# A change to a kernel

A Trainium2 kernel in raw Bass. Each change is traced through the code before it is run; then its result is given, and at the end why.

## The inputs

The reference program's inputs, by name, type and shape:

~~~text
L0_attn_x: float32 [2, 1024, 256]
L0_attn_norm_w: float32 [256]
L0_attn_norm_b: float32 [256]
L0_attn_x_proj_w: float32 [256, 256]
L0_attn_dt_proj_w: float32 [256, 128]
L0_attn_dt_proj_b: float32 [256]
L0_attn_A_log: float32 [256, 64]
L0_attn_D_param: float32 [256]
L0_attn_out_proj_w: float32 [256, 256]
L0_ffn_gate_w: float32 [64, 256]
L0_ffn_gate_bias: float32 [64]
L0_ffn_w_up_shared: float32 [256, 512]
L0_ffn_w_down_shared: float32 [512, 256]
L0_ffn_w1_experts: float32 [64, 256, 128]
L0_ffn_w2_experts: float32 [64, 128, 256]
~~~

## The kernel

This version passes the check below. Parts that the changes do not touch are left out, as marked.

~~~python
import numpy as np
import concourse.bass as bass
from concourse import mybir
from contextlib import ExitStack
P = 128
T = 2048
NBATCH = 2
L = T // NBATCH
D = 256
N = 64
RANK = 128
PERIOD = 64
EXPERTS, TOPK, GROUPS, TOPG = 64, 6, 8, 4
INTER, SHARED = 128, 512
SCALE = 2.5
EPS = 1e-5
BIG = 1e30
TT = T // P
BLK = 8
CH = D // BLK
PAIRS = CH // 2
SL = NBATCH * PAIRS
GRP = 8
NFILL = 4
PRE = 1
NPRE = PRE * SL
MPI = 12
MBUF = 3
NPAIR = MPI * (BLK - PRE)
NMT = 2 * NPAIR
NXT = NMT + 4
DLEAD, GLEAD = 3, 3
assert NMT >= (T * TOPK + EXPERTS * (P - 1)) // P
PARTS = 3
PLOAD = 16 * (2 * PARTS + 1)
RING = 12
def state_space_and_experts(nc, x, xprojT, dtT, vecs, A_l, outT, gateT, gbias, w_up, w_down, w_exp, out):
    f32, bf16 = mybir.dt.float32, mybir.dt.bfloat16
    i32, u32 = mybir.dt.int32, mybir.dt.uint32
    ALU, ACT, AX = mybir.AluOpType, mybir.ActivationFunctionType, mybir.AxisListType
    ctx = ExitStack()
    with ctx:
        def sb(name, shape, dt=f32):
            return ctx.enter_context(nc.sbuf_tensor(name, shape, dt))
        def sem(name):
            return ctx.enter_context(nc.semaphore(name))
        parts_d = nc.dram_tensor("parts_d", (2, PARTS, D + CH, T), bf16, kind="Internal").ap()
        xg_d = nc.dram_tensor("xg_d", (NXT * P, D), f32, kind="Internal").ap()
        yg_d = nc.dram_tensor("yg_d", (NMT * P, D), f32, kind="Internal").ap()
        ys_d = nc.dram_tensor("ys_d", (D, NBATCH, L), f32, kind="Internal").ap()
        map_d = nc.dram_tensor("map_d", (2 * P, 1), u32, kind="Internal").ap()
        X = sb("X", [P, TT, D])
        AD = X[:, :, :].rearrange("p (a b) d -> p a (b d)", a=4)
        XN = sb("XN", [P, TT, D])
        xnT = sb("xnT", [P, 2, T])
        vec = sb("vec", [P, 2, 4])
        wn = sb("wn", [P, TT, TOPK])
# ... lines 58 to 63 left out
        CB = sb("CB", [P, NBATCH, PERIOD, 32])
        H = sb("H", [P, 2 * GRP, L])
        U = sb("U", [P, 4, L])
        GS = sb("GS", [P, 2, L])
        PD = sb("PD", [PARTS * CH, NBATCH, L], bf16)
        PG = sb("PG", [PARTS * CH, NBATCH, L], bf16)
        sel = sb("sel", [PARTS * CH, PAIRS, P], bf16)
        YS = sb("YS", [P, 2, 512])
        XG = sb("XG", [P, MBUF, 2, D])
        WE = sb("WE", [P, MBUF, 2, 2 * INTER + D])
        W1 = WE[:, :, :, 0:2 * INTER].rearrange("p a u (k i) -> p a u k i", k=2)
        W2 = WE[:, :, :, 2 * INTER:]
        XT = sb("XT", [P, 2, 2, P])
        RL = sb("RL", [P, 2, P])
        AS = sb("AS", [P, 2, P])
        YO = sb("YO", [P, 2, 2, D])
        ps = ctx.enter_context(nc.psum_tensor("ps", [P, 8, 512], f32))
        xn2T = H[:, 0:4, :].rearrange("p (h b) t -> p h (b t)", h=2)
        dpre = H[:, 4:6, :].rearrange("p b t -> p (b t)")
        Wproj = H[:, 6, 0:768].rearrange("p (k m) -> p k m", k=2)
        Wdt = H[:, 6, 768:1024]
        Wgate = U[:, 3, 0:128].rearrange("p (k m) -> p k m", k=2)
        z_t = H[:, 7, :]
        e_t = H[:, 8, :]
        l_t = H[:, 9, :]
# ... lines 89 to 101 left out
        OH = H[:, 4:10, :]
# ... lines 103 to 122 left out
        x_again = sem("x_again")
# ... lines 124 to 157 left out
        g_bcast = sem("g_bcast")
        a_ready = sem("a_ready")
        g_dve = sem("g_dve")
# ... lines 161 to 163 left out
        scan_done = sem("scan_done")
        y_filled = sem("y_filled")
# ... lines 166 to 172 left out
        moe_out = sem("moe_out")
# ... lines 174 to 177 left out
        up_sq = sem("up_sq")
        fin_mm = sem("fin_mm")
        fin_free = sem("fin_free")
        comb = sem("comb")
        out_ready = sem("out_ready")
        out_stored = sem("out_stored")
        s_parts = [sem(f"parts_loaded{b}") for b in range(2)]
        s_ys = [sem(f"y_stored{b}") for b in range(2)]
        s_mx = [sem(f"moe_loaded{b}") for b in range(MBUF)]
        s_mo = [sem(f"moe_stored{b}") for b in range(2)]
        s_yT = sem("yT_loaded")
        s_g = [sem(f"rows_gathered{b}") for b in range(RING)]
        s_os = [sem(f"out_stored{b}") for b in range(2)]
        def row(n):
            return H[:, 8 + (n % RING) // 4, (n % 4) * D:(n % 4 + 1) * D]
        def at_least_0(value):
            return max(value, 0) if isinstance(value, int) else value
        def early(it, c):
            return isinstance(it, int) and it * SL + c < NPRE
        def by_vector(it, c):
            return it * SL + c if early(it, c) else NPRE + (it - PRE) * (SL // 2) + c // 2
        def by_gpsimd(it, c):
            return 0 if early(it, c) else (it - PRE) * (SL // 2) + (c + 1) // 2
        def on_gpsimd(it, c):
            return not early(it, c) and c % 2 == 0
        block = ctx.enter_context(nc.Block())
        JOBS = ([("xnT", q, "act") for q in range(8)] + [("xn2T", q, "dve") for q in range(8)]
                + [("logit", q, "act") for q in range(2)] + [("B", q, "dve") for q in range(4)]
                + [("dpre", q, "act") for q in range(4)] + [("dt", q, "dve") for q in range(8)]
                + [("C", q, "dve") for q in range(2)]
                + [("prefix", q, "dve") for q in range(4)])
        JN = {(k, q): n for n, (k, q, _) in enumerate(JOBS)}
        STORED = [0, 6, 12, 24]
        def evac_no(n):
            return sum(1 for _, _, c in JOBS[:n + 1] if c == JOBS[n][2])
        @block.sync
        def _(sp):
            xv = x.rearrange("(k p) d -> p k d", p=P)
            for c in range(4):
                sp.dma_start(X[:, 4 * c:4 * c + 4, :], xv[:, 4 * c:4 * c + 4, :]).then_inc(x_in, 16)
            sp.dma_start(vec[:, :, :], vecs).then_inc(w_in, 16)
            sp.dma_start(Wgate, gateT).then_inc(w_in, 16)
# ... lines 220 to 240 left out
            def load_parts(block_no, b):
                sp.dma_start(Acur[:, b, :], Aneg[:, bass.ds(block_no * PAIRS, PAIRS)]).then_inc(s_parts[b], 16)
                for kind, dst in ((0, PD), (1, PG)):
                    for a in range(PARTS):
                        sp.dma_start(dst[a * CH:(a + 1) * CH, b, :],
                                     parts_d[kind, a, bass.ds(block_no * CH, CH), b * L:(b + 1) * L])\
                            .then_inc(s_parts[b], 16)
# ... lines 248 to 256 left out
            sp.wait_ge(map_loaded, 16)
            def load_expert(m, par):
                sp.dma_start(XG[:, par, :, :],
                             xg_d[bass.ds(m * 2 * P, 2 * P), :].rearrange("(u p) d -> p u d", p=P))\
                    .then_inc(s_mx[par], 16)
                for u in range(2):
                    e = sp.value_load(emap[0:1, bass.ds(m * 2 + u, 1)], min_val=0, max_val=EXPERTS - 1)
                    sp.dma_start(WE[:, par, u, :],
                                 w_exp[bass.ds(e, 1)].rearrange("e p n -> (e p) n")).then_inc(s_mx[par], 16)
            def store_fill(F, blk, s, f):
                G = F // NFILL if isinstance(F, int) else None
                par = f % 2
                sp.wait_ge(y_evac, F + 1)
                b, half = (s // PAIRS), (s // GRP) % 2
                for d2 in range(2):
                    dst = ys_d.rearrange("(k w g q) b (f j x) -> k w b f q j g x", k=BLK, w=2, q=2, f=NFILL, j=4)
                    dst = dst[bass.ds(blk, 1), half, b, f, d2].rearrange("k j g x -> (k j) g x")
                    src = YS[d2:96 + d2 + 1:32, par, :].rearrange("j (g x) -> j g x", g=GRP)
                    sp.dma_start(dst, src).then_inc(s_ys[par], 16)
            def body(it, moe):
                for s in range(SL):
                    if s % PAIRS == 0:
                        sp.wait_ge(scan_done, it * SL + s)
                        load_parts(it + s // PAIRS, 1 - s // PAIRS)
                    j = s // 2
                    if moe and s % 2 == 0 and j < MPI:
                        m = (it - PRE) * MPI + j
                        sp.wait_ge(moe_L2, m + 1)
                        load_expert(m + 2, (j + 2) % MBUF)
                    if s % 2 == 1:
                        f = (s % GRP) // 2
                        F = (it * 4 + s // GRP - 1) * NFILL + f
                        if not (isinstance(F, int) and F < 0):
                            ps_, pblk = ((s - GRP), it) if s >= GRP else (s - GRP + SL, it - 1)
                            store_fill(F, pblk, ps_, f)
                    if moe and s % 2 == 1 and 1 <= j <= MPI:
                        sp.wait_ge(moe_out, (it - PRE) * MPI + j + 1)
                        sp.dma_start(yg_d[bass.ds(((it - PRE) * MPI + j - 1) * 2 * P, 2 * P), :]
                                     .rearrange("(u p) d -> p u d", p=P),
                                     YO[:, (j - 1) % 2, :, :]).then_inc(s_mo[(j - 1) % 2], 16)
            for it in range(PRE):
                body(it, False)
            sp.wait_ge(scattered, 16 * TT * TOPK)
            for m in range(MBUF - 1):
                load_expert(m, m)
            with sp.Fori(PRE, BLK) as it:
                body(it, True)
            for f in range(NFILL):
                store_fill((BLK * 4 - 1) * NFILL + f, BLK - 1, SL - GRP, f)
            sp.wait_ge(scan_done, BLK * SL)
            sp.wait_ge(gs_ready, by_gpsimd(BLK, GLEAD))
            sp.wait_ge(u_pool, by_gpsimd(BLK, GLEAD - 1) + 2)
            sp.wait_ge(g_dve, by_vector(BLK, GLEAD))
            sp.dma_start(X[:, :, :], xv).then_inc(x_again, 16)
            sp.dma_start(wup, w_up.rearrange("(k p) m -> p k m", p=P)).then_inc(wend_in, 16)
            sp.dma_start(wdn, w_down.rearrange("(k p) m -> p k m", p=P)).then_inc(wend_in, 16)
            sp.dma_start(wo, outT).then_inc(wend_in, 16)
            for par in range(2):
                sp.wait_ge(s_ys[par], 2 * 16 * (BLK * 4 * NFILL // 2))
            for h in range(2):
                sp.dma_start(H[:, 4 + 2 * h:6 + 2 * h, :],
                             ys_d[h * P:(h + 1) * P, :, :]).then_inc(s_yT, 16)
            for k in range(TT):
                sp.wait_ge(out_ready, k + 1)
                sp.dma_start(out[k * P:(k + 1) * P, :], YO[:, k % 2, 0, :]).then_inc(s_os[k % 2], 16)
            for par in range(2):
                sp.wait_ge(s_os[par], 16 * TT // 2)
                sp.wait_ge(s_mo[par], 16 * (NPAIR // 2 + 1))
            for par in range(MBUF):
                sp.wait_ge(s_mx[par], 48 * len(range(par, NPAIR + MBUF - 1, MBUF)))
            sp.wait_ge(s_parts[0], PLOAD * (BLK + 1))
        @block.gpsimd
        def _(pool):
            nc.gpsimd.memset(CB[:, :, :, :], 0.0).then_inc(zero_set, 1)
            nc.gpsimd.memset(ident[:, :], 0.0).then_inc(pchain, 1)
            nc.gpsimd.memset(sel[:, :, :], 0.0).then_inc(pchain, 1)
            pool.wait_ge(pchain, 1)
            nc.gpsimd.affine_select(out=ident[:, :], in_=ident[:, :], compare_op=ALU.not_equal, fill=1.0,
                                    base=0, pattern=[[-1, P]], channel_multiplier=1).then_inc(consts, 1)
            pool.wait_ge(pchain, 2)
            for a in range(PARTS):
                pool.wait_ge(consts, a + 1)
                v = sel[a * CH:(a + 1) * CH, :, :].rearrange("p j (h n) -> p j h n", h=2)
                nc.gpsimd.affine_select(out=v, in_=v, compare_op=ALU.not_equal, fill=1.0, base=0,
                                        pattern=[[-2, PAIRS], [-1, 2], [0, N]], channel_multiplier=1)\
                    .then_inc(consts, 1)
            pool.wait_ge(consts, 4)
            pool.wait_ge(parts_stored, 16 * (24 + 12))
            pool.wait_ge(dt_ready_p, 8)
            nc.gpsimd.memset(tri, 1.0).then_inc(pchain, 1)
            nc.gpsimd.memset(ltri, 1.0).then_inc(pchain, 1)
            nc.gpsimd.memset(onesb, 1.0).then_inc(consts, 1)
            nc.gpsimd.memset(U[:, 0, 0:1], 0.0).then_inc(u_pool, 2)
            nc.gpsimd.memset(U[:, 0, 1:2], 0.0).then_inc(moe_L2, 1)
            nc.gpsimd.memset(U[:, 0, 2:3], 0.0).then_inc(moe_out, 1)
            nc.gpsimd.memset(U[:, 0, 3:4], 0.0).then_inc(s_mo[0], 16)
            nc.gpsimd.memset(U[:, 0, 4:5], 0.0).then_inc(s_mo[1], 16)
            nc.gpsimd.iota(iota_e, pattern=[[1, EXPERTS]], base=0, channel_multiplier=0,
                           allow_small_or_imprecise_dtypes=True).then_inc(consts, 1)
            nc.gpsimd.iota(small[:, 800:802], pattern=[[P, 2]], base=0, channel_multiplier=1,
                           allow_small_or_imprecise_dtypes=True).then_inc(consts, 1)
            pool.wait_ge(pchain, 4)
            tv = tri.rearrange("p (g h) -> p g h", g=GROUPS)
            nc.gpsimd.affine_select(out=tv, in_=tv, compare_op=ALU.is_gt, fill=0.0, base=0,
                                    pattern=[[1, GROUPS], [-1, GROUPS]], channel_multiplier=0)\
                .then_inc(consts, 1)
            nc.gpsimd.affine_select(out=ltri, in_=ltri, compare_op=ALU.is_gt, fill=0.0, base=0,
                                    pattern=[[1, P]], channel_multiplier=-1).then_inc(consts, 1)
            def scatter(k, t):
                pool.indirect_dma_start(xg_d, bass.IndirectOffsetOnAxis(ap=slot[:, k, t:t + 1].bitcast(u32), axis=0),
                                        XN[:, t, :], None).then_inc(scattered, 16)
            def body(it):
                for s in range(SL):
                    c = s + GLEAD - 1
                    if on_gpsimd(it, c):
                        pool.wait_ge(gs_ready, by_gpsimd(it, c) + 1)
                        pool.wait_ge(scan_done, it * SL + c - 3)
                        b = c // PAIRS % NBATCH
                        nc.gpsimd.tensor_tensor(U[:, c % 4, :], GS[:, c // 2 % 2, :], B2[:, b * L:(b + 1) * L],
                                                ALU.mult).then_inc(u_pool, 1)
            pool.wait_ge(slots_ready, 1)
            pool.wait_ge(zeros_stored, 16 * ((NXT + 7) // 8))
            for k in range(TOPK):
                for t in range(TT):
                    scatter(k, t)
            for it in range(PRE):
                body(it)
            with pool.Fori(PRE, BLK) as it:
                body(it)
            for par in range(2):
                pool.wait_ge(s_mo[par], 16 * (NPAIR // 2 + 1))
            pool.wait_ge(y_filled, BLK * 4 * NFILL)
            for t in range(TT):
                for k in range(TOPK):
                    n = t * TOPK + k
                    pool.wait_ge(comb, at_least_0(n - RING + 1))
                    pool.indirect_dma_start(row(n), None, yg_d,
                                            bass.IndirectOffsetOnAxis(ap=slot[:, k, t:t + 1].bitcast(u32), axis=0))\
                        .then_inc(s_g[n % RING], 16)
        @block.scalar
        def _(act):
            for ln in range(2):
                act.wait_ge(stats_ready, ln + 1)
                nc.scalar.activation(rstd[:, :], rtmp[:, 0, :], ACT.Sqrt).then_inc(sqrt_ready, 1)
            for q in range(8):
                act.wait_ge(job_done, JN["xnT", q] + 1)
                h, g4 = q % 2, q // 2
                nc.scalar.copy(xnT[:, h, 512 * g4:512 * g4 + 512], ps[:, JN["xnT", q] % 8, :])\
                    .then_inc(act_evac, 1)
            for q in range(2):
                n = JN["logit", q]
                act.wait_ge(job_done, n + 1)
                nc.scalar.activation(U[:, 2, q * 512:(q + 1) * 512], ps[:, n % 8, :], ACT.Exp, scale=-1.0)\
                    .then_inc(act_evac, 1)
            act.wait_ge(w_in, 80)
            nc.scalar.activation(Aneg[:, 0:P], Aneg[:, 0:P], ACT.Exp).then_inc(a_exp, 1)
            for q in range(4):
                n = JN["dpre", q]
                act.wait_ge(job_done, n + 1)
                nc.scalar.copy(dpre[:, 512 * q:512 * q + 512], ps[:, n % 8, :]).then_inc(act_evac, 1)
            for q in range(4):
                act.wait_ge(z_ready, q + 1)
                nc.scalar.activation(e_t, e_t, ACT.Exp).then_inc(e_ready, 1)
                act.wait_ge(e_ready, 2 * q + 1)
                nc.scalar.activation(l_t, e_t, ACT.Ln, bias=1.0).then_inc(e_ready, 1)
                for kind in range(2):
                    act.wait_ge(dt_ready_p, 2 * q + kind + 1)
                    act.wait_ge(parts_stored, 16 * STORED[q])
                    nc.scalar.copy(prt3[:, 2 * kind, :], dtg[:, kind, :]).then_inc(part1_ready, 1)
                for kind in range(2):
                    act.wait_ge(part2_ready, 2 * q + kind + 1)
                    nc.scalar.copy(prt3[:, 2 * kind + 1, :], res[:, kind, :]).then_inc(part1_ready, 1)
            act.wait_ge(parts_stored, 16 * (24 + 12))
            def decay(it, c):
                b, pair = c // PAIRS % NBATCH, c % PAIRS
                if pair == 0:
                    act.wait_ge(s_parts[b], (it + c // SL + 1) * PLOAD)
                act.wait_ge(scan_done, at_least_0(it * SL + c - 3))
                for k in range(2):
                    act.wait_ge(dt_bcast, 2 * (it * SL + c) + k + 1)
                    nc.scalar.activation(AD[:, c % 4, 512 * k:512 * k + 512], ps[:, k, :], ACT.Exp,
                                         scale=Acur[:, b, pair:pair + 1]).then_inc(a_ready, 1)
            def body(it, moe):
                for s in range(SL):
                    if moe and s % 2 == 0 and s // 2 < MPI:
                        act.wait_ge(moe_T, (it - PRE) * MPI + s // 2 + 1)
                        nc.scalar.copy(XT[:, :, :, :].rearrange("p u k t -> p (u k t)"), ps[:, 7, :]).then_inc(moe_xT, 1)
                    if moe and s % 2 == 1 and s // 2 < MPI:
                        act.wait_ge(moe_L1, (it - PRE) * MPI + s // 2 + 1)
                        nc.scalar.activation(RL[:, :, :], ps[:, 4, 0:2 * P].rearrange("p (u t) -> p u t", u=2), ACT.Relu)\
                            .then_inc(moe_relu, 1)
                    decay(it, s + DLEAD)
                    if s % 2 == 1:
                        f = (s % GRP) // 2
                        evac_fill((it * 4 + s // GRP - 1) * NFILL + f, f)
                    c = s + GLEAD
                    if on_gpsimd(it, c):
                        act.wait_ge(g_bcast, it * SL + c + 1)
                        act.wait_ge(u_pool, by_gpsimd(it, c) + 1)
                        nc.scalar.copy(GS[:, c // 2 % 2, :].rearrange("p (a c) -> p a c", a=2), ps[:, 2:4, :])\
                            .then_inc(gs_ready, 1)
            def evac_fill(F, f):
                if isinstance(F, int) and F < 0:
                    return
                act.wait_ge(y_filled, F + 1)
                act.wait_ge(s_ys[f % 2], at_least_0(32 * (F // 2) if isinstance(F, int) else (F - f % 2) * 16))
                nc.scalar.copy(YS[:, f % 2, :], ps[:, 6, :]).then_inc(y_evac, 1)
            for c in range(DLEAD):
                decay(0, c)
            for it in range(PRE):
                body(it, False)
            with act.Fori(PRE, BLK) as it:
                body(it, True)
            for f in range(NFILL):
                evac_fill((BLK * 4 - 1) * NFILL + f, f)
            act.wait_ge(u_pool, by_gpsimd(BLK, GLEAD - 1) + 2)
            act.wait_ge(g_dve, by_vector(BLK, GLEAD))
            for q in range(4):
                for it_ in range(4):
                    n = 4 * q + it_
                    act.wait_ge(up_mm, n + 1)
                    act.wait_ge(up_sq, at_least_0(n - 1))
                    nc.scalar.activation(U[:, n % 2, 0:512], ps[:, n % 2, :], ACT.Relu).then_inc(up_relu, 1)
        @block.vector
        def _(dve):
            count = [0]
            def link(ins):
                count[0] += 1
                ins.then_inc(chain, 1)
                dve.wait_ge(chain, count[0])
            V = nc.vector
# ... lines 488 to 512 left out
            for q in range(8):
# ... lines 514 to 516 left out
                V.tensor_scalar(xn2T[:, h, 512 * g4:512 * g4 + 512], ps[:, n % 8, :], vec[:, h, 0:1], vec[:, h, 1:2],
                                ALU.mult, ALU.add).then_inc(dve_evac, 1)
            for q in range(4):
                n = JN["B", q]
                dve.wait_ge(job_done, n + 1)
                V.tensor_copy(B2[:, 512 * q:512 * q + 512], ps[:, n % 8, :]).then_inc(dve_evac, 1)
            dve.wait_ge(a_exp, 1)
            V.tensor_scalar(Aneg[:, 0:P], Aneg[:, 0:P], -1.0, None, ALU.mult).then_inc(aneg_ready, 1)
            V.memset(Aneg[:, P:], 0.0).then_inc(aneg_ready, 1)
            for q in range(4):
# ... lines 527 to 532 left out
                dve.wait_ge(dve_evac, evac_no(n))
                V.scalar_tensor_tensor(e_t, z_t, -1.0, z_t, ALU.mult, ALU.min).then_inc(z_ready, 1)
                dve.wait_ge(e_ready, 2 * q + 2)
                link(V.tensor_scalar(u_t, e_t, 1.0, None, ALU.add))
# ... lines 537 to 553 left out
            for b in range(2):
                n = JN["C", b]
                dve.wait_ge(job_done, n + 1)
                V.tensor_copy(CB[0:N, b, :, 0], ps[0:N, n % 8, 0:PERIOD])
                V.tensor_copy(CB[N:P, b, :, 1], ps[N:P, n % 8, 0:PERIOD]).then_inc(dve_evac, 1)
            dve.wait_ge(split_ready, 8)
            dve.wait_ge(act_evac, evac_no(JN["dpre", 3]))
# ... lines 561 to 618 left out
            for q in range(4):
                n = JN["prefix", q]
                dve.wait_ge(job_done, n + 1)
                dst = pos if q < 2 else tot
                V.tensor_copy(dst[:, 512 * (q % 2):512 * (q % 2) + 512], ps[:, n % 8, :]).then_inc(dve_evac, 1)
            dve.wait_ge(dve_evac, evac_no(JN["prefix", 3]))
            run = t64(rb)
# ... lines 626 to 642 left out
            for c in range(2):
                link(V.tensor_scalar(one, incl, small[:, 800 + c:801 + c], None, ALU.is_le))
                link(V.tensor_reduce(small[:, 810 + c:811 + c], one, AX.X, ALU.add))
            link(V.tensor_scalar(small[:, 810:812], small[:, 810:812], float(EXPERTS - 1), None, ALU.min))
            V.tensor_copy(small[:, 820:822].bitcast(u32), small[:, 810:812]).then_inc(map_ready, 1)
            for k in range(TOPK):
                link(V.tensor_tensor(ra, OH[:, k, :], pos, ALU.mult))
                link(V.tensor_reduce(rc[:, 256 + 16 * k:272 + 16 * k], t64(ra), AX.X, ALU.add))
            V.tensor_copy(slot[:, :, :], rc[:, 256:256 + 96].rearrange("p (k t) -> p k t", k=TOPK))\
                .then_inc(slots_ready, 1)
            dve.wait_ge(map_stored, 32)
            dve.wait_ge(slots_ready, 1)
            def product(it, c):
                b = c // PAIRS % NBATCH
                dve.wait_ge(g_bcast, it * SL + c + 1)
                V.tensor_tensor(U[:, c % 4, :].rearrange("p (a c) -> p a c", a=2), ps[:, 2:4, :],
                                B2[:, b * L:(b + 1) * L].rearrange("p (a c) -> p a c", a=2), ALU.mult)\
                    .then_inc(g_dve, 1)
            def scan(it, s):
                if s % GRP == 0:
                    dve.wait_ge(y_filled, at_least_0((it * 4 + s // GRP - 1) * NFILL))
                if on_gpsimd(it, s):
                    dve.wait_ge(u_pool, by_gpsimd(it, s) + 3)
                else:
                    dve.wait_ge(g_dve, by_vector(it, s) + 1)
                dve.wait_ge(a_ready, 2 * (it * SL + s + 1))
                V.tensor_tensor_scan(H[:, (s // GRP % 2) * GRP + s % GRP, :],
                                     AD[:, s % 4, :], U[:, s % 4, :], 0.0, ALU.mult, ALU.add).then_inc(scan_done, 1)
            def body(it, moe):
                for s in range(SL):
                    if s % 2 == 0:
                        scan(it, s)
                        scan(it, s + 1)
                    j = s // 2
                    m = (it - PRE) * MPI + j
                    if not on_gpsimd(it, s + GLEAD):
                        product(it, s + GLEAD)
                    if moe and s % 2 == 1 and 1 <= j <= MPI:
                        dve.wait_ge(moe_L2, m + 1)
                        dve.wait_ge(s_mo[(j - 1) % 2], (m - 1 - (j - 1) % 2) * 8 + 16)
                        V.tensor_copy(YO[:, (j - 1) % 2, :, :].rearrange("p u d -> p (u d)"), ps[:, 5, :])\
                            .then_inc(moe_out, 1)
                    if moe and s % 2 == 1 and j < MPI:
                        dve.wait_ge(moe_relu, m + 1)
                        V.tensor_tensor(AS[:, :, :], RL[:, :, :], RL[:, :, :], ALU.mult).then_inc(moe_sq, 1)
            for c in range(GLEAD):
                product(0, c)
            for it in range(PRE):
                body(it, False)
            with dve.Fori(PRE, BLK) as it:
                body(it, True)
            dve.wait_ge(s_yT, 32)
            dve.wait_ge(x_again, 16)
            for h in range(2):
                for b in range(2):
                    yv = H[:, 4 + 2 * h + b, :].rearrange("p (r c) -> p r c", r=PERIOD)
                    xv = xnT[:, h, b * L:(b + 1) * L].rearrange("p (c r) -> p r c", r=PERIOD)
                    zv = H[:, 12 + 2 * h + b, :].rearrange("p (c r) -> p r c", r=PERIOD)
                    V.scalar_tensor_tensor(zv, xv, vec[:, h, 3:4], yv, ALU.mult, ALU.add).then_inc(z2_ready, 1)
            for q in range(4):
                for i4 in range(4):
                    n = 4 * q + i4
                    dve.wait_ge(up_relu, n + 1)
                    V.tensor_tensor(H[:, i4 // 2, (i4 % 2) * 512:(i4 % 2) * 512 + 512], U[:, n % 2, 0:512],
                                    U[:, n % 2, 0:512], ALU.mult).then_inc(up_sq, 1)
                for t in range(4 * q, 4 * q + 4):
                    for k in range(TOPK):
                        n = t * TOPK + k
                        dve.wait_ge(s_g[n % RING], 16 * (n // RING + 1))
                        if n:
                            dve.wait_ge(comb, n)
                        V.scalar_tensor_tensor(X[:, t, :], row(n), wn[:, t, k:k + 1], X[:, t, :], ALU.mult, ALU.add)\
                            .then_inc(comb, 1)
                    dve.wait_ge(comb, TOPK * (t + 1))
                    dve.wait_ge(fin_mm, t + 1)
                    if t < 2:
                        dve.wait_ge(s_mo[t % 2], 16 * (NPAIR // 2 + 1))
                    else:
                        dve.wait_ge(s_os[t % 2], 16 * (t // 2))
                    V.tensor_tensor(YO[:, t % 2, 0, :], ps[:, 2 + t % 2, 0:D], X[:, t, :], ALU.add)\
                        .then_inc(out_ready, 1)
        @block.tensor
        def _(pe):
            mm = nc.tensor.matmul
            for n, (kind, q, _) in enumerate(JOBS):
                bank = ps[:, n % 8, :]
                if n >= 8 and JOBS[n - 8][2] == "act":
                    pe.wait_ge(act_evac, evac_no(n - 8))
                elif n >= 8:
                    pe.wait_ge(dve_evac, evac_no(n - 8))
                if kind in ("xnT", "xn2T"):
                    if q == 0:
                        pe.wait_ge(consts, 1)
                        pe.wait_ge(xn_ready, 1 if kind == "xnT" else 2)
                    src = XN if kind == "xnT" else XN2
                    h, g4 = q % 2, q // 2
# ... lines 739 to 775 left out
            def y_quarter(f, s, b, qq, last):
                hb = H[:, (s // GRP % 2) * GRP:(s // GRP % 2) * GRP + GRP, :]\
                    .rearrange("p g (c r) -> p g c r", r=PERIOD)
                for j in range(4):
                    r = f * 16 + j * 4 + qq
                    o = ps[32 * j:32 * j + 32, 6, :].rearrange("p (g a c) -> p g a c", g=GRP, a=4)[:, :, qq, :]
                    ins = mm(o, CB[:, b, r, :], hb[:, :, :, r], start=True, stop=True)
                if last:
                    ins.then_inc(y_filled, 1)
            def bcast_dt(it, c):
                b, pair = c // PAIRS % NBATCH, c % PAIRS
                if pair == 0:
                    pe.wait_ge(s_parts[b], (it + c // SL + 1) * PLOAD)
                for k in range(2):
                    pe.wait_ge(a_ready, at_least_0(2 * (it * SL + c - 1) + k + 1))
                    mm(ps[:, k, :], sel[:, pair, :], PD[:, b, 512 * k:512 * k + 512],
                       start=True, stop=True).then_inc(dt_bcast, 1)
            def bcast_g(it, c):
                b, pair = c // PAIRS % NBATCH, c % PAIRS
                if pair == 0:
                    pe.wait_ge(s_parts[b], (it + c // SL + 1) * PLOAD)
                if on_gpsimd(it, c - 1):
                    pe.wait_ge(gs_ready, by_gpsimd(it, c))
                else:
                    pe.wait_ge(g_dve, by_vector(it, c))
                for k in range(2):
                    ins = mm(ps[:, 2 + k, :], sel[:, pair, :], PG[:, b, 512 * k:512 * k + 512],
                             start=True, stop=True)
                ins.then_inc(g_bcast, 1)
            def body(it, moe):
                for s in range(SL):
                    j = s // 2
                    m = (it - PRE) * MPI + j
                    par = j % MBUF
                    if moe and s % 2 == 0 and j < MPI:
                        pe.wait_ge(s_mx[par], (m - par) * 16 + 48)
                        for n in range(4):
                            ins = nc.tensor.transpose(ps[:, 7, n * P:(n + 1) * P],
                                                      XG[:, par, n // 2, n % 2 * P:(n % 2 + 1) * P], ident[:, :])
                        ins.then_inc(moe_T, 1)
                    if moe and s % 2 == 1 and j < MPI:
                        pe.wait_ge(moe_xT, m + 1)
                        for u in range(2):
                            for k in range(2):
                                ins = mm(ps[:, 4, u * P:(u + 1) * P], W1[:, par, u, k, :], XT[:, u, k, :],
                                         start=(k == 0), stop=(k == 1))
                        ins.then_inc(moe_L1, 1)
                    bcast_dt(it, s + DLEAD)
                    Fg = it * 4 + s // GRP - 1
                    if not (isinstance(Fg, int) and Fg < 0):
                        yb, f, hf = (s - GRP) % SL // PAIRS, (s % GRP) // 2, s % 2
                        if (f, hf) == (0, 0):
                            pe.wait_ge(scan_done, (Fg + 1) * GRP)
                        if hf == 0:
                            pe.wait_ge(y_evac, Fg * NFILL + f)
                        y_quarter(f, (s - GRP) % SL, yb, 2 * hf, False)
                        y_quarter(f, (s - GRP) % SL, yb, 2 * hf + 1, hf == 1)
                    if moe and s % 2 == 0 and 1 <= j <= MPI:
                        pe.wait_ge(moe_sq, m)
                        pe.wait_ge(moe_out, m)
                        for u in range(2):
                            ins = mm(ps[:, 5, u * D:(u + 1) * D], AS[:, u, :], W2[:, (j - 1) % MBUF, u, :],
                                     start=True, stop=True)
                        ins.then_inc(moe_L2, 1)
                    bcast_g(it, s + GLEAD)
            for c in range(GLEAD):
                bcast_g(0, c)
            for c in range(DLEAD):
                bcast_dt(0, c)
            for it in range(PRE):
                body(it, False)
            with pe.Fori(PRE, BLK) as it:
                body(it, True)
            for f in range(NFILL):
                if f == 0:
                    pe.wait_ge(scan_done, BLK * SL)
                pe.wait_ge(y_evac, at_least_0((BLK * 4 - 1) * NFILL + f))
                for qq in range(4):
                    y_quarter(f, SL - GRP, 1, qq, qq == 3)
            pe.wait_ge(a_ready, 2 * (BLK * SL + DLEAD))
            pe.wait_ge(g_dve, by_vector(BLK, GLEAD))
            pe.wait_ge(gs_ready, by_gpsimd(BLK, GLEAD))
            pe.wait_ge(wend_in, 48)
            for q in range(4):
                for i4 in range(4):
                    n = 4 * q + i4
                    pe.wait_ge(up_relu, at_least_0(n - 1))
                    for k in range(2):
                        ins = mm(ps[:, n % 2, :], wup[:, k, i4 * P:(i4 + 1) * P], xnT[:, k, 512 * q:512 * q + 512],
# ... lines 865 to 868 left out
                for t in range(4 * q, 4 * q + 4):
                    pe.wait_ge(out_ready, at_least_0(t - 1))
                    b = t // 8
                    o = ps[:, 2 + t % 2, 0:D]
# ... lines 873 to 879 left out
def kernel(**inputs):
# ... lines 881 to 885 left out
    def rows(m):
        return m.reshape(2, P, -1).transpose(1, 0, 2)
# ... lines 888 to 903 left out
    args = [nc.dram_tensor(k, v.shape, mybir.dt.from_np(v.dtype), kind="ExternalInput").ap() for k, v in arrays.items()]
    args.append(nc.dram_tensor("out_dram", (T, D), mybir.dt.float32, kind="ExternalOutput").ap())
# ... lines 906 to 909 left out
~~~

## The check

Each version is built for the chip and then run in the instruction-level simulator with its race detector on. The run must end, and the outputs must be finite and agree with the reference within bounds. A version can fail by a data race, a semaphore race, a deadlock, NaN or inf, wrong values, a read of memory that it has not written, or a refusal by the build. The simulator fills memory that was never written with NaN and refuses most reads of bytes that still belong to an earlier tile.

## Change 1, to the kernel above

~~~diff
--- before.py
+++ after.py
@@ -24,13 +24,14 @@
 NFILL = 4
 PRE = 1
 NPRE = PRE * SL
-MPI = 12
+LATE = (BLK - 1) * SL + 3
+MPI = 15
 MBUF = 3
-NPAIR = MPI * (BLK - PRE)
+NPAIR = MPI * (BLK - 1 - PRE)
 NMT = 2 * NPAIR
 NXT = NMT + 4
 DLEAD, GLEAD = 3, 3
-assert NMT >= (T * TOPK + EXPERTS * (P - 1)) // P
+assert LATE == (BLK - 1) * SL + GLEAD and NMT >= (T * TOPK + EXPERTS * (P - 1)) // P
 PARTS = 3
 PLOAD = 16 * (2 * PARTS + 1)
 RING = 12
@@ -76,7 +77,7 @@
         XT = sb("XT", [P, 2, 2, P])
         RL = sb("RL", [P, 2, P])
         AS = sb("AS", [P, 2, P])
-        YO = sb("YO", [P, 2, 2, D])
+        YO = sb("YO", [P, MBUF, 2, D])
         ps = ctx.enter_context(nc.psum_tensor("ps", [P, 8, 512], f32))
         xn2T = H[:, 0:4, :].rearrange("p (h b) t -> p h (b t)", h=2)
         dpre = H[:, 4:6, :].rearrange("p b t -> p (b t)")
@@ -184,22 +185,30 @@
         s_parts = [sem(f"parts_loaded{b}") for b in range(2)]
         s_ys = [sem(f"y_stored{b}") for b in range(2)]
         s_mx = [sem(f"moe_loaded{b}") for b in range(MBUF)]
-        s_mo = [sem(f"moe_stored{b}") for b in range(2)]
+        s_mo = [sem(f"moe_stored{b}") for b in range(MBUF)]
         s_yT = sem("yT_loaded")
         s_g = [sem(f"rows_gathered{b}") for b in range(RING)]
         s_os = [sem(f"out_stored{b}") for b in range(2)]
         def row(n):
-            return H[:, 8 + (n % RING) // 4, (n % 4) * D:(n % 4 + 1) * D]
+            return WE[:, n % RING // 4, n % 4 // 2, n % 2 * D:(n % 2 + 1) * D]
         def at_least_0(value):
             return max(value, 0) if isinstance(value, int) else value
-        def early(it, c):
-            return isinstance(it, int) and it * SL + c < NPRE
+        def vector_tile(i):
+            return i < NPRE or i >= LATE or i % 2 == 1
         def by_vector(it, c):
-            return it * SL + c if early(it, c) else NPRE + (it - PRE) * (SL // 2) + c // 2
+            if isinstance(it, int):
+                return sum(vector_tile(i) for i in range(it * SL + c))
+            return NPRE + (it - PRE) * (SL // 2) + c // 2
         def by_gpsimd(it, c):
-            return 0 if early(it, c) else (it - PRE) * (SL // 2) + (c + 1) // 2
+            if isinstance(it, int):
+                return it * SL + c - by_vector(it, c)
+            return (it - PRE) * (SL // 2) + (c + 1) // 2
         def on_gpsimd(it, c):
-            return not early(it, c) and c % 2 == 0
+            return not vector_tile(it * SL + c) if isinstance(it, int) else c % 2 == 0
+        def two_g(it, c):
+            return isinstance(it, int) and (it * SL + c < NPRE or it * SL + c >= LATE)
+        def g_bank(it, c):
+            return 2 + 2 * (it * SL + c) % 4 if two_g(it, c) else 2
         block = ctx.enter_context(nc.Block())
         JOBS = ([("xnT", q, "act") for q in range(8)] + [("xn2T", q, "dve") for q in range(8)]
                 + [("logit", q, "act") for q in range(2)] + [("B", q, "dve") for q in range(4)]
@@ -293,21 +302,22 @@
                         sp.wait_ge(moe_out, (it - PRE) * MPI + j + 1)
                         sp.dma_start(yg_d[bass.ds(((it - PRE) * MPI + j - 1) * 2 * P, 2 * P), :]
                                      .rearrange("(u p) d -> p u d", p=P),
-                                     YO[:, (j - 1) % 2, :, :]).then_inc(s_mo[(j - 1) % 2], 16)
+                                     YO[:, (j - 1) % MBUF, :, :]).then_inc(s_mo[(j - 1) % MBUF], 16)
             for it in range(PRE):
                 body(it, False)
             sp.wait_ge(scattered, 16 * TT * TOPK)
             for m in range(MBUF - 1):
                 load_expert(m, m)
-            with sp.Fori(PRE, BLK) as it:
+            with sp.Fori(PRE, BLK - 1) as it:
                 body(it, True)
+            sp.dma_start(XN[:, :, :], xv).then_inc(x_again, 16)
+            body(BLK - 1, False)
             for f in range(NFILL):
                 store_fill((BLK * 4 - 1) * NFILL + f, BLK - 1, SL - GRP, f)
             sp.wait_ge(scan_done, BLK * SL)
             sp.wait_ge(gs_ready, by_gpsimd(BLK, GLEAD))
             sp.wait_ge(u_pool, by_gpsimd(BLK, GLEAD - 1) + 2)
             sp.wait_ge(g_dve, by_vector(BLK, GLEAD))
-            sp.dma_start(X[:, :, :], xv).then_inc(x_again, 16)
             sp.dma_start(wup, w_up.rearrange("(k p) m -> p k m", p=P)).then_inc(wend_in, 16)
             sp.dma_start(wdn, w_down.rearrange("(k p) m -> p k m", p=P)).then_inc(wend_in, 16)
             sp.dma_start(wo, outT).then_inc(wend_in, 16)
@@ -321,8 +331,8 @@
                 sp.dma_start(out[k * P:(k + 1) * P, :], YO[:, k % 2, 0, :]).then_inc(s_os[k % 2], 16)
             for par in range(2):
                 sp.wait_ge(s_os[par], 16 * TT // 2)
-                sp.wait_ge(s_mo[par], 16 * (NPAIR // 2 + 1))
             for par in range(MBUF):
+                sp.wait_ge(s_mo[par], 16 * (NPAIR // MBUF + 1))
                 sp.wait_ge(s_mx[par], 48 * len(range(par, NPAIR + MBUF - 1, MBUF)))
             sp.wait_ge(s_parts[0], PLOAD * (BLK + 1))
         @block.gpsimd
@@ -349,8 +359,8 @@
             nc.gpsimd.memset(U[:, 0, 0:1], 0.0).then_inc(u_pool, 2)
             nc.gpsimd.memset(U[:, 0, 1:2], 0.0).then_inc(moe_L2, 1)
             nc.gpsimd.memset(U[:, 0, 2:3], 0.0).then_inc(moe_out, 1)
-            nc.gpsimd.memset(U[:, 0, 3:4], 0.0).then_inc(s_mo[0], 16)
-            nc.gpsimd.memset(U[:, 0, 4:5], 0.0).then_inc(s_mo[1], 16)
+            for par in range(MBUF):
+                nc.gpsimd.memset(U[:, 0, 3 + par:4 + par], 0.0).then_inc(s_mo[par], 16)
             nc.gpsimd.iota(iota_e, pattern=[[1, EXPERTS]], base=0, channel_multiplier=0,
                            allow_small_or_imprecise_dtypes=True).then_inc(consts, 1)
             nc.gpsimd.iota(small[:, 800:802], pattern=[[P, 2]], base=0, channel_multiplier=1,
@@ -381,11 +391,13 @@
                     scatter(k, t)
             for it in range(PRE):
                 body(it)
-            with pool.Fori(PRE, BLK) as it:
+            with pool.Fori(PRE, BLK - 1) as it:
                 body(it)
-            for par in range(2):
-                pool.wait_ge(s_mo[par], 16 * (NPAIR // 2 + 1))
-            pool.wait_ge(y_filled, BLK * 4 * NFILL)
+            body(BLK - 1)
+            for par in range(MBUF):
+                pool.wait_ge(s_mo[par], 16 * (NPAIR // MBUF + 1))
+            pool.wait_ge(s_mx[(NPAIR + 1) % MBUF], 48 * ((NPAIR + 1) // MBUF + 1))
+            pool.wait_ge(s_mx[NPAIR % MBUF], 48 * (NPAIR // MBUF + 1))
             for t in range(TT):
                 for k in range(TOPK):
                     n = t * TOPK + k
@@ -465,8 +477,9 @@
                 decay(0, c)
             for it in range(PRE):
                 body(it, False)
-            with act.Fori(PRE, BLK) as it:
+            with act.Fori(PRE, BLK - 1) as it:
                 body(it, True)
+            body(BLK - 1, False)
             for f in range(NFILL):
                 evac_fill((BLK * 4 - 1) * NFILL + f, f)
             act.wait_ge(u_pool, by_gpsimd(BLK, GLEAD - 1) + 2)
@@ -655,7 +668,9 @@
             def product(it, c):
                 b = c // PAIRS % NBATCH
                 dve.wait_ge(g_bcast, it * SL + c + 1)
-                V.tensor_tensor(U[:, c % 4, :].rearrange("p (a c) -> p a c", a=2), ps[:, 2:4, :],
+                if two_g(it, c):
+                    dve.wait_ge(scan_done, at_least_0(it * SL + c - 3))
+                V.tensor_tensor(U[:, c % 4, :].rearrange("p (a c) -> p a c", a=2), ps[:, g_bank(it, c):g_bank(it, c) + 2, :],
                                 B2[:, b * L:(b + 1) * L].rearrange("p (a c) -> p a c", a=2), ALU.mult)\
                     .then_inc(g_dve, 1)
             def scan(it, s):
@@ -679,20 +694,32 @@
                         product(it, s + GLEAD)
                     if moe and s % 2 == 1 and 1 <= j <= MPI:
                         dve.wait_ge(moe_L2, m + 1)
-                        dve.wait_ge(s_mo[(j - 1) % 2], (m - 1 - (j - 1) % 2) * 8 + 16)
-                        V.tensor_copy(YO[:, (j - 1) % 2, :, :].rearrange("p u d -> p (u d)"), ps[:, 5, :])\
+                        dve.wait_ge(s_mo[(j - 1) % MBUF], (it - PRE) * (16 * MPI // MBUF) + (j - 1) // MBUF * 16 + 16)
+                        V.tensor_copy(YO[:, (j - 1) % MBUF, :, :].rearrange("p u d -> p (u d)"), ps[:, 5, :])\
                             .then_inc(moe_out, 1)
                     if moe and s % 2 == 1 and j < MPI:
                         dve.wait_ge(moe_relu, m + 1)
                         V.tensor_tensor(AS[:, :, :], RL[:, :, :], RL[:, :, :], ALU.mult).then_inc(moe_sq, 1)
+                    if isinstance(it, int) and it == BLK - 1 and s >= 1:
+                        for n in range(TT * TOPK * (s - 1) // (SL - 1), TT * TOPK * s // (SL - 1)):
+                            combine(n)
+            def combine(n):
+                t, k = n // TOPK, n % TOPK
+                dve.wait_ge(s_g[n % RING], 16 * (n // RING + 1))
+                if n:
+                    dve.wait_ge(comb, n)
+                else:
+                    dve.wait_ge(x_again, 16)
+                V.scalar_tensor_tensor(XN[:, t, :], row(n), wn[:, t, k:k + 1], XN[:, t, :], ALU.mult, ALU.add)\
+                    .then_inc(comb, 1)
             for c in range(GLEAD):
                 product(0, c)
             for it in range(PRE):
                 body(it, False)
-            with dve.Fori(PRE, BLK) as it:
+            with dve.Fori(PRE, BLK - 1) as it:
                 body(it, True)
+            body(BLK - 1, False)
             dve.wait_ge(s_yT, 32)
-            dve.wait_ge(x_again, 16)
             for h in range(2):
                 for b in range(2):
                     yv = H[:, 4 + 2 * h + b, :].rearrange("p (r c) -> p r c", r=PERIOD)
@@ -706,20 +733,12 @@
                     V.tensor_tensor(H[:, i4 // 2, (i4 % 2) * 512:(i4 % 2) * 512 + 512], U[:, n % 2, 0:512],
                                     U[:, n % 2, 0:512], ALU.mult).then_inc(up_sq, 1)
                 for t in range(4 * q, 4 * q + 4):
-                    for k in range(TOPK):
-                        n = t * TOPK + k
-                        dve.wait_ge(s_g[n % RING], 16 * (n // RING + 1))
-                        if n:
-                            dve.wait_ge(comb, n)
-                        V.scalar_tensor_tensor(X[:, t, :], row(n), wn[:, t, k:k + 1], X[:, t, :], ALU.mult, ALU.add)\
-                            .then_inc(comb, 1)
-                    dve.wait_ge(comb, TOPK * (t + 1))
                     dve.wait_ge(fin_mm, t + 1)
                     if t < 2:
-                        dve.wait_ge(s_mo[t % 2], 16 * (NPAIR // 2 + 1))
+                        dve.wait_ge(s_mo[t % 2], 16 * (NPAIR // MBUF + 1))
                     else:
                         dve.wait_ge(s_os[t % 2], 16 * (t // 2))
-                    V.tensor_tensor(YO[:, t % 2, 0, :], ps[:, 2 + t % 2, 0:D], X[:, t, :], ALU.add)\
+                    V.tensor_tensor(YO[:, t % 2, 0, :], ps[:, 2 + t % 2, 0:D], XN[:, t, :], ALU.add)\
                         .then_inc(out_ready, 1)
         @block.tensor
         def _(pe):
@@ -794,12 +813,17 @@
                 b, pair = c // PAIRS % NBATCH, c % PAIRS
                 if pair == 0:
                     pe.wait_ge(s_parts[b], (it + c // SL + 1) * PLOAD)
-                if on_gpsimd(it, c - 1):
+                if two_g(it, c) and two_g(it, c - 1) and two_g(it, c - 2):
+                    pe.wait_ge(g_dve, at_least_0(by_vector(it, c - 1)))
+                elif on_gpsimd(it, c - 1):
                     pe.wait_ge(gs_ready, by_gpsimd(it, c))
                 else:
                     pe.wait_ge(g_dve, by_vector(it, c))
+                if isinstance(it, int) and it * SL + c == LATE:
+                    pe.wait_ge(moe_out, NPAIR + 1)
+                gb = g_bank(it, c)
                 for k in range(2):
-                    ins = mm(ps[:, 2 + k, :], sel[:, pair, :], PG[:, b, 512 * k:512 * k + 512],
+                    ins = mm(ps[:, gb + k, :], sel[:, pair, :], PG[:, b, 512 * k:512 * k + 512],
                              start=True, stop=True)
                 ins.then_inc(g_bcast, 1)
             def body(it, moe):
@@ -844,8 +868,9 @@
                 bcast_dt(0, c)
             for it in range(PRE):
                 body(it, False)
-            with pe.Fori(PRE, BLK) as it:
+            with pe.Fori(PRE, BLK - 1) as it:
                 body(it, True)
+            body(BLK - 1, False)
             for f in range(NFILL):
                 if f == 0:
                     pe.wait_ge(scan_done, BLK * SL)
~~~

### Trace

1. Hunks in diff order.
 - Constants: MPI=15, NPAIR=15·6=90, NMT=180, NXT=184, LATE=7·32+3=227.
 - `YO` grows to [P,3,2,256]; `s_mo` grows to three semaphores.
 - `row(n)` moves from H to WE.
 - `vector_tile`, `by_vector`, `by_gpsimd`, `on_gpsimd`, `two_g`, `g_bank`: tiles 0..31 and 227 onward go to Vector and alternate bank pairs 2-3 and 4-5.
 - Sync: the loop stops at block 7, block 7 is peeled, x reloads into XN.
 - GpSimd: three seeds, peeled body, new waits before the gathers, `y_filled` wait dropped.
 - Scalar: peeled body.
 - Vector: `product` bank and wait, YO index, `combine` inside block 7, final add from XN.
 - PE: `bcast_g` waits and bank, peeled body.

2. Sizes. 180 ≥ (12288+8128)//128 = 159. Prefetch reaches m=91: xg_d rows end at 92·256 = 23552 = 184·128, and map entry 183 is below 256. The assert on LATE holds.

3. Space. Printed buffers come to 196 KiB, or 200704 bytes, plus vec 32 and wn 384. B2 must hold 2048 f32 columns (8192), ident 512, Aneg about 576, Acur 128, slot 384, and emap up to 1024. That is about 211936 against about 212,800 usable. The declarations on lines 58-63 are left out, so the total is an estimate; it does not show an overflow.

4. Expert counters. MPI=15 is a multiple of 3, so m%3 = j%3. PE waits `(m - par) * 16 + 48`: 48 for m=0, 96 for m=3, 1440 for m=89 (par 2, 30 loads). Each value matches whole loads. The L2 for j=15 falls at s=30, its copy and store at s=31. These fit in SL=32.

5. YO. Each buffer gets 5 stores (80) per block plus a seed of 16. The wait `(it - PRE) * (16 * MPI // MBUF) + (j - 1) // MBUF * 16 + 16` gives 16 at first use, 32 for j-1=3, and 480 for the last block's j-1=14 (400+64+16). All 29 earlier stores of that buffer plus the seed are then in. The final value is 16·31 = 496, as waited.

6. Can a gather hit a live WE? The 12 rows fill WE's 3072 floats exactly. The s_mo waits follow the last store, hence moe_out, hence the last L2. Overrun loads m=90 and 91 target buffers 0 and 1; the new s_mx waits ask 48·31 for each, their full count. Buffer 2's last load preceded its L2. Closed. Ring reuse is closed by `pool.wait_ge(comb, at_least_0(n - RING + 1))`.

7. XN. Scatters read XN; Sync has passed `sp.wait_ge(scattered, 16 * TT * TOPK)` before the reload. `combine(0)` waits x_again 16. The slice bounds run from 0 (s=1) to 96 (s=31), so all terms are added. The removed `dve.wait_ge(comb, TOPK * (t + 1))` leaves only combine(95) without a direct wait before t=15's add. Combine(95) precedes every up_sq on Vector; Scalar waits up_sq and Vector then waits up_relu. The Trainium skill calls ScalarE and VectorE strict FIFO, and those cross-engine waits complete the round trip before t=15. Closed.

8. Tile counts. GpSimd tiles are the even ones from 32 to 226, 98 in all; u_pool ends at 100, which `by_gpsimd(BLK, GLEAD - 1) + 2` asks. Vector tiles up to 258 number 161, the final g_dve value. The peeled GpSimd body handles only tile 226 (gs_ready 98, scan_done 223). Scan of 226 waits 97+3=100. Register forms agree with the integer forms at blocks 1 and 6.

9. Late banks. `2 + 2 * (it * SL + c) % 4` gives 2 for even and 4 for odd tiles. Tile 227 uses banks 4-5, after moe_out 91. That orders Vector's bank 5 read and, through moe_sq and L2, Scalar's bank 4 read. Tile 228 waits for all Vector tiles through 227; tile 229 waits for 227, its bank's last user. Tile 226's bank 2-3 read is closed by gs_ready 98.

10. U. Product 227 overwrites slot 3 and waits scan_done 224, so scan 223 is finished. Product 228 waits 225. Both scans were issued earlier in the same body, so no cycle arises.

11. Early banks. Tile 32 returns to bank 2 with g_dve 32, so tile 31's bank 4-5 read is done before block 1's L1 writes bank 4. At the start, tile 1 now writes banks 4-5, where prefix jobs n=36 and 37 left results that Vector copies out. Does anything order them? In `bcast_g(0, 1)` the g_dve target is 0. Tile 0 waits only s_parts[0]. The printed lines of `bcast_g` do not close this. The end of the PE job section (739 to 775) and Sync's first load (248 to 256) are left out, so a fence there can be neither asserted nor denied. Bank 0's first `bcast_dt` likewise waits a_ready 0, so the fence for the job phase, whatever form it has, lies in those lines. Left as the open risk.

12. Deadlock. Vector in block 7 waits for gathers. These need stores from block 6, tile 226 and earlier combines. Sync reaches those stores with scan_done values Vector has already given. PE's wait for moe_out 91 needs Vector's s=31 of block 6, which needs no later PE work. No cycle.

13. Tail loads. wup, wdn and wo have addresses in left-out lines. Their Sync waits on scan_done, gs_ready, u_pool and g_dve all remain with matching totals. The final PE bank 2-3 use follows g_dve 161.

14. Weighing. Counters, banks late in the run, ring reuse and XN order all close. The riskiest new access is the gather into WE, closed by `pool.wait_ge(s_mx[(NPAIR + 1) % MBUF], ...)` and its neighbours. One thing not closed by a printed line is tile 1's write to banks 4-5 against the prefix copies, which would be a data race if no job-phase fence covers n=36 and 37. No certain fault is shown, so a pass is forecast with moderate confidence.

Verdict before the run: it passes the check (chance of passing: 58 in 100).

### Result

The version passed the check.

## Why change 1 passed

A near version failed with a data race:

~~~text
RaceCondition: Single-core race (core 0)
WRITE(U) without proper synchronization with prior op READ(U) which is DVE instruction #309, but this WRITE is only synchronized with DVE instructions through #308.
Prior Instruction I-4188 : DVE TensorScalarPtr wait:S[a_ready]>=2 out=[dt.float32@H_set:[[16384, 128], [1, 1024]]] in=[dt.float32@X_set:[[4096, 128], [1, 1024]], 0, dt.float32@U_set:[[4096, 128], [1, 1024]]] op0=AluOpType.mult reverse0=False op1=AluOpType.add reverse1=False apply_transpose=False is_tensor_scalar_addr=False is_scalar_tensor_tensor=True is_tensor_tensor_scan=True negate_second_output=False  update:S[scan_done]++1
[cut]
~~~

From that version to this one:

~~~diff
--- before.py
+++ after.py
@@ -669,4 +669,6 @@
                 b = c // PAIRS % NBATCH
                 dve.wait_ge(g_bcast, it * SL + c + 1)
+                if two_g(it, c):
+                    dve.wait_ge(scan_done, at_least_0(it * SL + c - 3))
                 V.tensor_tensor(U[:, c % 4, :].rearrange("p (a c) -> p a c", a=2), ps[:, g_bank(it, c):g_bank(it, c) + 2, :],
                                 B2[:, b * L:(b + 1) * L].rearrange("p (a c) -> p a c", a=2), ALU.mult)\
@@ -818,4 +820,6 @@
                 else:
                     pe.wait_ge(g_dve, by_vector(it, c))
+                if isinstance(it, int) and it * SL + c == LATE:
+                    pe.wait_ge(moe_out, NPAIR + 1)
                 gb = g_bank(it, c)
                 for k in range(2):
~~~

The easiest place to break is reuse of a `U` slot once early and late products alternate between two bank pairs. `U[:, c % 4, :]` gives tile 4 the slot that scan 0 reads.

In the kernel before the change `bcast_g(0, 4)` waited for `g_dve` 4, which is product 3. Vector issues product 3 after scans 0 and 1, so `g_bcast` 5 carried scan 0's completion to product 4. With two pairs, `pe.wait_ge(g_dve, at_least_0(by_vector(it, c - 1)))` asks only for 3, which is product 2, issued before scan 0. That ordering is gone.

The near version's message fits. Its prior instruction waits `a_ready` at 2, which is scan 0, DVE #309. The write is covered only through #308, which is product 2, the last product before the body. The printed part of the message does not name the writer, but the next write to `U[:, 0, :]` after scan 0 is product 4, and its `g_bcast` 5 rests on just `g_dve` 3.

The added `dve.wait_ge(scan_done, at_least_0(it * SL + c - 3))` asks for 1 at tile 4, so scan 0 has finished. Tile 227 waits for 224. The other added line, the `moe_out` wait, acts only at tile 227 and plays no part in this fault.

The rule the race detector applies here is that a later write on the Vector engine needs a wait that covers the earlier read, directly or through another engine, or an explicit drain. The near version was not run on a chip, and two Vector instructions, scan 1 and product 3, stand between the pair.

The trace in hindsight. Step 10 decided the real point, but only for late tiles: 227 with 224 and 228 with 225. The early case, tile 4 with scan 0, was never worked, though the same line closes it. Step 14 named the gather into `WE` as riskiest, which the near run does not bear out.

One statement in step 10 is false: of its two scans only 224 is issued in the peeled body, while scan 223 is issued in the loop's last pass, block 6. It is still issued earlier, so the conclusion that there is no cycle stands.

Step 11's doubt about tile 1 and the prefix copies in banks 4-5 is settled for the simulator: no race was reported. Steps 3, 11 and 13 rested on left-out lines; the pass shows that the space estimate caused no refusal.

To carry over. When a second PSUM bank pair lets a producer run one tile further ahead, check whether the old, tighter wait also ordered reuse of another buffer, here `U` against its scan, and recount it at the first reused slot.
